# A change to a kernel

A Trainium2 kernel in Tile for eight cores. Each change is traced through the code before it is run; then its result is given, and at the end why.

## The inputs

From the reference program:

~~~python
kernel_name = 'mk_adaln_d1_jaxref_r8_0bcd7a'
~~~

The reference program's inputs, by name, type and shape, before any split over the cores:

~~~text
L0_attn_x: bfloat16 [2, 1024, 256]
L0_attn_W_qkvz: bfloat16 [12288, 256]
L0_attn_W_ba: bfloat16 [64, 256]
L0_attn_conv_w: bfloat16 [8192, 4]
L0_attn_dt_bias: bfloat16 [32]
L0_attn_A_log: bfloat16 [32]
L0_attn_norm_w: bfloat16 [128]
L0_attn_W_out: bfloat16 [256, 4096]
L0_ffn_gate_weight: bfloat16 [8, 256]
L0_ffn_gate_up_weights: bfloat16 [8, 352, 256]
L0_ffn_down_weights: bfloat16 [8, 256, 176]
L0_ffn_shared_gate_up: bfloat16 [704, 256]
L0_ffn_shared_down: bfloat16 [256, 352]
L0_c: bfloat16 [2, 256]
L0_wmod: bfloat16 [256, 1536]
~~~

## The kernel

This version passes the check below. Parts that the changes do not touch are left out, as marked.

~~~python
import math
import numpy as np
import ml_dtypes
import concourse.bass as bass
import concourse.tile as tile
from concourse import mybir
from concourse.kernels.custom_comms.mesh import (
    tile_mesh_allgather_device,
    tile_mesh_reducescatter_device,
)
F32 = mybir.dt.float32
BF = mybir.dt.bfloat16
U8 = mybir.dt.uint8
AF = mybir.ActivationFunctionType
OP = mybir.AluOpType
AX = mybir.AxisListType
ALL = ("core_a", "core_b", "hbm")
GROUPS = [list(range(8))]
def input_shard_spec():
    return {
        "L0_attn_W_qkvz": (ALL, None),
        "L0_attn_W_ba": (ALL, None),
        "L0_attn_dt_bias": (ALL,),
        "L0_attn_A_log": (ALL,),
        "L0_attn_W_out": (None, ALL),
    }
LEVELS = (2, 4, 8, 16, 32)
class PeClock:
    def __init__(self, eng):
        self.eng = eng
        self.t = 0.0
    def _add(self, k, m, n):
        c = max(n * 0.00052, 0.03)
        if k <= 64:
            c *= 0.5
        if m <= 64:
            c *= 0.5
        self.t += max(c, 0.009)
    def matmul(self, out, lhsT, rhs, **kw):
        n = 1
        for v in rhs.shape[1:]:
            n *= v
        self._add(lhsT.shape[0], lhsT.shape[1], n)
        return self.eng.matmul(out, lhsT, rhs, **kw)
    def transpose(self, out, in_, ident):
        self._add(in_.shape[0], in_.shape[1], in_.shape[0])
        return self.eng.transpose(out, in_, ident)
def _const_tables():
    p = np.arange(128)
    half = p // 64
    q = p % 64
    same = half[:, None] == half[None, :]
    ident = np.eye(128)
    ubd = same & (q[:, None] <= q[None, :])
    lbd = same & (q[:, None] > q[None, :])
    h0 = np.repeat((half == 0)[:, None], 128, 1)
    h1 = np.repeat((half == 1)[:, None], 128, 1)
    i = np.arange(64)
    neg = np.where(i[None, :] < q[:, None], -30000.0, 0.0)
    tri = (q[:, None] <= i[None, :])
    i64 = (q[:, None] == i[None, :])
    big = np.concatenate([ident, ubd, lbd, h0, h1, neg, tri, i64], axis=1).astype(ml_dtypes.bfloat16)
    masks = []
    for b in (1,) + LEVELS:
        blk = (q[:, None] // (2 * b) == i[None, :] // (2 * b))
        m = blk & ((q[:, None] // b) % 2 == 0) & ((i[None, :] // b) % 2 == 1)
        masks.append(m)
    m = np.stack(masks, axis=1).astype(np.uint8)
    flat = np.arange(1408) // 176
    sel = (flat[None, :] == np.arange(8)[:, None]).astype(ml_dtypes.bfloat16)
    return big, m.reshape(128, -1), sel
def kernel(tc: tile.TileContext, ins: dict, outs: list) -> None:
    nc = tc.nc
    V, A, G, T, SY = nc.vector, nc.scalar, nc.gpsimd, PeClock(nc.tensor), nc.sync
    x = ins["L0_attn_x"].rearrange("b s d -> (b s) d")
    wqkvz = ins["L0_attn_W_qkvz"]
    out = outs[0]
    big_np, mask_np, sel_np = _const_tables()
    big_d = nc.inline_tensor(big_np, name="cbig")
    mask_d = nc.inline_tensor(mask_np, name="cmask")
    sel_d = nc.inline_tensor(sel_np, name="csel")
    import contextlib
    es = contextlib.ExitStack()
    with es:
        cst = es.enter_context(tc.sbuf_pool(name="cst", bufs=1))
        gen = es.enter_context(tc.psum_pool(name="gen", bufs=2))
        tps = es.enter_context(tc.psum_pool(name="tps", bufs=1))
        rps = es.enter_context(tc.psum_pool(name="rps", bufs=1))
        gtp = es.enter_context(tc.sbuf_pool(name="gtp", bufs=1))
        sp = es.enter_context(tc.sbuf_pool(name="sp", bufs=2))
        kqp = es.enter_context(tc.sbuf_pool(name="kqp", bufs=3))
        stp = es.enter_context(tc.sbuf_pool(name="stp", bufs=2))
        tp1 = es.enter_context(tc.sbuf_pool(name="tp1", bufs=1))
        eap = contextlib.ExitStack()
        ap_ = eap.enter_context(tc.sbuf_pool(name="ap", bufs=1))
        esu = contextlib.ExitStack()
        su = esu.enter_context(tc.sbuf_pool(name="su", bufs=1))
        def gps(shape, dtype=F32):
            return gen.tile(shape, dtype, tag="p", name="p")
        def tb_(i, shape, dtype=F32):
            return tps.tile(shape, dtype, tag=f"t{i}", name=f"t{i}")
        trot = [0]
        def gpt(shape, dtype=F32):
            trot[0] = (trot[0] + 1) % 3
            return tb_(trot[0], shape, dtype)
        pid = SY.partition_id()
        A.preload_act_table_set("natural_log_exp_and_others")
        big = cst.tile([128, 832], BF, name="big")
# ... lines 109 to 116 left out
        xin = su.tile([128, 16, 256], BF, name="xin")
        wq = su.tile([128, 12, 256], BF, name="wq")
        wmod = su.tile([128, 2, 1536], BF, name="wmod")
        def ld_x(s):
            for b in range(2):
                i = b * 8 + 2 * s
                SY.dma_start(out=xin[:, i:i + 2, :], in_=x[i * 128:(i + 2) * 128, :].rearrange("(t p) d -> p t d", p=128))
        def ld_mod(j):
            A.dma_start(out=wmod[:, :, j * 512:(j + 1) * 512], in_=ins["L0_wmod"][:, j * 512:(j + 1) * 512].rearrange("(k p) o -> p k o", p=128))
        csb = cst.tile([2, 256], BF, name="csb")
        G.dma_start(out=csb[:], in_=ins["L0_c"][:, :])
# ... lines 128 to 132 left out
        cw = cst.tile([128, 2, 4, 4], BF, name="cw")
# ... lines 134 to 138 left out
        masks = cst.tile([128, 6, 64], U8, name="masks")
        G.dma_start(out=masks[:], in_=mask_d[:].rearrange("p (l i) -> p l i", l=6))
        wba = cst.tile([8, 256], BF, name="wba")
        G.dma_start(out=wba[:], in_=ins["L0_attn_W_ba"][:, :])
        dtb = cst.tile([128, 4], BF, name="dtb")
        alog = cst.tile([128, 4], BF, name="alog")
        G.dma_start(out=dtb[:], in_=ins["L0_attn_dt_bias"][:].partition_broadcast(128))
        G.dma_start(out=alog[:], in_=ins["L0_attn_A_log"][:].partition_broadcast(128))
        normw = cst.tile([128, 1], BF, name="normw")
        G.dma_start(out=normw[:], in_=ins["L0_attn_norm_w"][:].unsqueeze(1))
        wo = cst.tile([128, 2, 512], BF, name="wo")
        G.dma_start(out=wo[:], in_=ins["L0_attn_W_out"][:, :].rearrange("(k p) f -> p k f", p=128))
        for s in range(1, 4):
            ld_x(s)
        for j in (1, 2):
            ld_mod(j)
        ET = mybir.EngineType
        eman = contextlib.ExitStack()
        eman.enter_context(tc.manual_schedule(engines={ET.PE, ET.Activation, ET.DVE, ET.Pool}))
        eps5 = cst.tile([128, 1], F32, name="eps5")
        V.memset(eps5[:], 1e-5)
        epsk = cst.tile([128, 1], F32, name="epsk")
        V.memset(epsk[:], 1.28e-4)
        zero1 = cst.tile([128, 1], F32, name="zero1")
        V.memset(zero1[:], 0.0)
        one1 = cst.tile([128, 1], F32, name="one1")
        V.memset(one1[:], 1.0)
        half = cst.tile([128, 1], F32, name="half")
        V.memset(half[:], 0.5)
        mhalf = cst.tile([128, 1], F32, name="mhalf")
        V.memset(mhalf[:], -0.5)
        ones32 = cst.tile([128, 128], F32, name="ones32")
        V.memset(ones32[:], 1.0)
        ebase = cst.tile([128, 1], F32, name="ebase")
        V.memset(ebase[:], math.e)
        onesb = cst.tile([128, 1], BF, name="onesb")
        V.memset(onesb[:], 1.0)
        onesm = cst.tile([128, 128], F32, name="onesm")
        V.memset(onesm[:], 1.0 / 256.0)
        T1b = [cst.tile([128, 8, 2, 128], BF, name=f"T1b{i}") for i in range(2)]
        ATb = [cst.tile([128, 8, 2, 128], BF, name=f"ATb{i}") for i in range(2)]
        c32 = cst.tile([128, 2, 2], F32, name="c32")
        scf = cst.tile([128, 2, 2], F32, name="scf")
        sc = cst.tile([128, 2, 3, 2], BF, name="sc")
        def SC1():
            cps0 = gpt([128, 2, 2], BF)
            for kt in range(2):
                T.transpose(cps0[:, kt], csb[:, kt * 128:(kt + 1) * 128], big[0:2, 0:2])
            V.tensor_copy(c32[:], cps0[:])
            A.activation(scf[:], c32[:], AF.Exp, scale=-1.0)
        def SC2():
            V.tensor_scalar(scf[:], scf[:], 1.0, None, OP.add)
            V.reciprocal(scf[:], scf[:])
            V.tensor_tensor(out=scf[:], in0=scf[:], in1=c32[:], op=OP.mult)
            for j in range(3):
                V.tensor_copy(sc[:, :, j, :], scf[:])
                if j < 2:
                    V.tensor_tensor(out=scf[:], in0=scf[:], in1=sc[:, :, j, :], op=OP.subtract)
        mod = cst.tile([128, 6, 2, 2], F32, name="mod")
        modv = mod[:].rearrange("p a k b -> p (a k) b")
        def MODgen(j3):
            mps = gps([128, 4, 3, 2])
            for j in range(4):
                for kt in range(2):
                    T.matmul(mps[:, j].rearrange("p a b -> p (a b)"), wmod[:, kt, j3 * 512 + j * 128:j3 * 512 + (j + 1) * 128], sc[:, kt].rearrange("p a b -> p (a b)"), start=(kt == 0), stop=(kt == 1))
            mv3 = modv[:, j3 * 4:(j3 + 1) * 4]
            V.tensor_copy(mv3, mps[:, :, 2, :])
            V.tensor_tensor(out=mv3, in0=mv3, in1=mps[:, :, 1, :], op=OP.add)
            V.tensor_tensor(out=mv3, in0=mv3, in1=mps[:, :, 0, :], op=OP.add)
            for j in (1, 4):
                if j // 2 == j3:
                    V.tensor_scalar(mod[:, j], mod[:, j], 1.0, None, OP.add)
            for j in (2, 5):
                if j // 2 != j3:
                    continue
                mneg = cst.tile([128, 2, 2], F32, name=f"mneg{j}")
                V.tensor_scalar(mneg[:], mod[:, j], -1.0, None, OP.mult)
                V.tensor_tensor(out=mneg[:], in0=mneg[:], in1=mod[:, j], op=OP.max)
                V.tensor_scalar(mneg[:], mneg[:], 0.25, None, OP.max)
                msgn = cst.tile([128, 2, 2], F32, name=f"msgn{j}")
                V.tensor_scalar(msgn[:], mod[:, j], 0.0, 2.0, OP.is_ge, OP.mult)
                V.tensor_scalar(msgn[:], msgn[:], -1.0, None, OP.add)
                V.tensor_tensor(out=mod[:, j], in0=mneg[:], in1=msgn[:], op=OP.mult)
            yield
        WT = ap_.tile([128, 2, 1536], BF, name="WT")
        def WTR(g):
            for kt in range(2):
                ps = gps([128, 768], BF)
                for t in range(6):
                    T.transpose(ps[:, t * 128:(t + 1) * 128], wq[:, g * 6 + t, kt * 128:(kt + 1) * 128], ident)
                A.copy(WT[:, kt, g * 768:(g + 1) * 768], ps[:])
        diag = ap_.tile([128, 8, 4, 128], BF, name="diag")
        cw32 = cst.tile([128, 8, 4], F32, name="cw32")
        nexpA = cst.tile([128, 4], F32, name="nexpA")
        dtb32 = cst.tile([128, 4], F32, name="dtb32")
        WbaT = cst.tile([128, 2, 8], BF, name="WbaT")
        def SMALL():
            V.tensor_copy(cw32[:], cw[:].rearrange("p k c t -> p (k c) t"))
            V.tensor_copy(dtb32[:], dtb[:])
            A.activation(nexpA[:], alog[:], AF.Exp)
            V.tensor_scalar(nexpA[:], nexpA[:], -1.0, None, OP.mult)
            ps = gpt([128, 2, 8], BF)
            for kt in range(2):
                T.transpose(ps[:, kt, :], wba[:, kt * 128:(kt + 1) * 128], big[0:8, 0:8])
            V.tensor_copy(WbaT[:], ps[:])
        st6 = cst.tile([128, 16, 6], F32, name="st6")
        mv = cst.tile([128, 4, 4, 2], F32, name="mv")
        rstd = cst.tile([128, 4, 4], F32, name="rstd")
        hT = ap_.tile([128, 2, 16, 2, 64], BF, name="hT")
        xnp = esu.enter_context(tc.sbuf_pool(name="xnp", bufs=2))
        def STATS(s, js):
            for j in js:
                i = (j // 2) * 8 + 2 * s + j % 2
                V.bn_stats(st6[:, i, :], xin[:, i, :])
                V.bn_aggr(mv[:, s, j, :], st6[:, i, :])
        def RSTD(s):
            V.tensor_scalar(rstd[:, s], mv[:, s, :, 1], 1e-5, None, OP.add)
            G.tensor_tensor(out=rstd[:, s], in0=rstd[:, s], in1=mhalf[:].broadcast_to([128, 4]), op=OP.pow)
        def LNgen(s):
            xn = xnp.tile([128, 4, 256], BF, name="xn")
            for b in range(2):
                for k in range(2):
                    i = b * 8 + 2 * s + k
                    j = b * 2 + k
                    V.tensor_scalar(xn[:, j, :], xin[:, i, :], mv[:, s, j, 0:1], rstd[:, s, j:j + 1], OP.subtract, OP.mult)
            for kt in range(2):
                ps = gps([128, 2, 256], BF)
                for b in range(2):
                    for k in range(2):
                        T.transpose(ps[:, b, k * 128:(k + 1) * 128], xn[:, b * 2 + k, kt * 128:(kt + 1) * 128], ident)
                for b in range(2):
                    if b:
                        V.tensor_scalar(hT[:, kt, 4 * s:4 * s + 4, b, :], ps[:, b, :].rearrange("p (c t) -> p c t", c=4), mod[:, 1, kt, b:b + 1], mod[:, 0, kt, b:b + 1], OP.mult, OP.add)
                    else:
                        A.activation(hT[:, kt, 4 * s:4 * s + 4, b, :], ps[:, b, :].rearrange("p (c t) -> p c t", c=4), AF.Identity, bias=mod[:, 0, kt, b:b + 1], scale=mod[:, 1, kt, b:b + 1])
                yield
        beta = cst.tile([128, 32, 2], F32, name="beta")
        ghl = cst.tile([128, 2, 64], BF, name="ghl")
        ec = cst.tile([128, 4, 64], F32, name="ec")
        negeg = cst.tile([128, 64], F32, name="negeg")
        E = [cst.tile([128, 16, 64], BF, name=f"E{s}") for s in range(4)]
        def G1gen(s0, s1):
            n = 4 * (s1 - s0)
            us = slice(16 * s0, 16 * s1)
            bap = gps([128, n, 8])
            for c in range(n):
                for kt in range(2):
                    T.matmul(bap[:, c, :], hT[:, kt, 4 * s0 + c].rearrange("p b t -> p (b t)"), WbaT[:, kt, :], start=(kt == 0), stop=(kt == 1))
            ba = gtp.tile([128, n, 2, 2, 2], F32, name=f"ba{s0}")
# ... lines 288 to 290 left out
            A.activation(bb, bq, AF.Exp, scale=-1.0)
            V.tensor_scalar(bb, bb, 1.0, None, OP.add)
            V.reciprocal(bb, bb)
            ax = gtp.tile([128, n, 4], F32, name=f"ax{s0}")
            V.tensor_tensor(out=ax[:].rearrange("p c (k r) -> p c k r", k=2), in0=ba[:, :, :, 1, :], in1=dtb32[:].rearrange("p (k r) -> p k r", k=2).unsqueeze(1).broadcast_to([128, n, 2, 2]), op=OP.add)
            an = gtp.tile([128, n, 4], F32, name=f"an{s0}")
            V.tensor_scalar(an[:], ax[:], -1.0, None, OP.mult)
            V.tensor_tensor(out=an[:], in0=an[:], in1=ax[:], op=OP.min)
            A.activation(an[:], an[:], AF.Exp)
            A.activation(an[:], an[:], AF.Ln, bias=one1[:])
            V.tensor_scalar(ax[:], ax[:], 0.0, None, OP.max)
            V.tensor_tensor(out=an[:], in0=an[:], in1=ax[:], op=OP.add)
            V.tensor_tensor(out=an[:], in0=an[:], in1=nexpA[:].unsqueeze(1).broadcast_to([128, n, 4]), op=OP.mult)
            gg = an[:].rearrange("p c f -> p (c f)")
# ... lines 305 to 307 left out
        def G2gen(s0, s1):
# ... lines 309 to 311 left out
            def mk_rh(s):
                rh = rhs[s] = gtp.tile([128, 16, 64], BF, name=f"rh{s % 2}")
                (V if s == 0 else G).tensor_tensor(out=rh[:], in0=tri.unsqueeze(1).broadcast_to([128, 16, 64]), in1=ghl[:, 0, 16 * s:16 * s + 16].unsqueeze(2).broadcast_to([128, 16, 64]), op=OP.mult)
            for s in range(s0, min(s0 + 2, s1)):
                mk_rh(s)
# ... lines 317 to 332 left out
        nwn = cst.tile([128, 1], F32, name="nwn")
        WoT = cst.tile([128, 4, 256], BF, name="WoT")
        def DIAG(e, cs):
            for c in cs:
                for t in range(4):
                    e.tensor_scalar(diag[:, c, t, :], ident, cw32[:, c, t:t + 1], None, OP.mult)
        def WOgen():
            V.tensor_scalar(nwn[:], normw[:], -1.0, None, OP.mult)
            ps = gps([128, 4, 256], BF)
            for hd in range(4):
                for dt in range(2):
                    T.transpose(ps[:, hd, dt * 128:(dt + 1) * 128], wo[:, dt, hd * 128:(hd + 1) * 128], ident)
            V.tensor_scalar(WoT[:], ps[:], nwn[:], None, OP.mult)
            yield
        yT = cst.tile([128, 2, 4, 64], BF, name="yT")
        HALO = [cst.tile([128, 8, 2, 3], BF, name=f"halo{i}") for i in range(3)]
        XB, KQ, VT, ZS, KD, WTD, EPS2, PART = ({} for _ in range(8))
        XS = [None]
        done = {"W": set(), "C": set(), "T": set(), "D": set(), "CONV": set(), "V": set(), "Z": set()}
        def PROJgen(s):
            Xb = XB[s] = [tp1.tile([128, 2, 259], BF, name=f"Xb{c}") for c in range(8)]
            for c in (1, 0, 5, 4, 2, 3, 6, 7):
                if s == 0:
                    V.memset(Xb[c][:, :, 0:3], 0.0)
                else:
                    G.tensor_copy(Xb[c][:, :, 0:3], HALO[s - 1][:, c])
                wcol = (c // 4) * 768 + (c % 4) * 128
                ps = gps([128, 4, 2, 64])
                for kt in range(2):
                    T.matmul(ps[:], WT[:, kt, wcol:wcol + 128], hT[:, kt, 4 * s:4 * s + 4], start=(kt == 0), stop=(kt == 1))
                (V.tensor_copy if s == 0 and c % 2 == 0 else A.copy)(Xb[c][:, :, 3:259].rearrange("p b (c t) -> p c b t", c=4), ps[:])
                if s < 3:
                    G.tensor_copy(HALO[s][:, c], Xb[c][:, :, 256:259])
                yield
        def CONVgen(s):
            Xb = XB[s]
            kq = KQ[s] = [kqp.tile([128, 4, 2, 2, 64], BF, name=f"kq{k}") for k in range(2)]
            for k in range(2):
                for ty in (1, 0):
                    c = k * 4 + ty
                    ps = gps([128, 2, 256])
                    for t in range(4):
                        T.matmul(ps[:], diag[:, c, t, :], Xb[c][:, :, t:t + 256], start=(t == 0), stop=(t == 3))
                    A.activation(kq[k][:, :, 1 - ty], ps[:].rearrange("p b (c t) -> p c b t", c=4), AF.Silu)
                    if (k, ty) == (1, 0):
                        done["CONV"].add(s)
                    yield
        def Vgen(s):
            Xb = XB[s]
            while s >= 2 and s - 2 not in done["C"]:
                yield "wait"
            vt = VT[s] = sp.tile([128, 8, 2, 128], BF, name="vt")
            for c4 in range(4):
                ps = gps([128, 2, 2, 128])
                for k in range(2):
                    for r in range(2):
                        c = k * 4 + 2 + r
                        for t in range(4):
                            for b in range(2):
                                o0 = c4 * 64 + t
                                T.matmul(ps[b * 64:(b + 1) * 64, k, r, :], Xb[c][:, b, o0:o0 + 64], diag[:, c, t, :], start=(t == 0), stop=(t == 3))
                A.activation(vt[:, 2 * c4:2 * c4 + 2], ps[:], AF.Silu)
                yield
            done["V"].add(s)
        def Zgen(s):
            while s >= 2 and s - 2 not in done["D"]:
                yield "wait"
            zs = ZS[s] = sp.tile([128, 16, 128], BF, name="zs")
            for c4 in range(4):
                ps = gps([128, 2, 256])
                for k in range(2):
                    wcol = k * 768 + 512
                    for kt in range(2):
                        T.matmul(ps[:, k, :], hT[:, kt, 4 * s + c4].rearrange("p b t -> p (b t)"), WT[:, kt, wcol:wcol + 256], start=(kt == 0), stop=(kt == 1))
                A.activation(zs[:, 4 * c4:4 * c4 + 4].rearrange("p u d -> p (u d)"), ps[:].rearrange("p k f -> p (k f)"), AF.Silu)
                yield
            done["Z"].add(s)
        def second(ap, b):
            return ap.rearrange("p u (n t) -> p u n t", t=2 * b)[:, :, :, b:]
        def Tgen(s):
            kq = KQ[s]
            us = slice(16 * s, 16 * s + 16)
            sq = [tp1.tile([128, 4, 2, 2, 64], BF, name=f"sq{k}") for k in range(2)]
            for k in range(2):
                V.tensor_tensor(out=sq[k][:], in0=kq[k][:], in1=kq[k][:], op=OP.mult)
            X = tp1.tile([128, 8, 2, 64], BF, name="X")
# ... lines 419 to 427 left out
            KQs = tp1.tile([128, 8, 64], BF, name="KQs")
# ... lines 429 to 435 left out
            ss = tp1.tile([128, 8, 2], F32, name="ss")
            V.tensor_scalar(ss[:], ssp[:], 1.28e-4, None, OP.add)
            rk2 = tp1.tile([128, 8], F32, name="rk2")
            V.reciprocal(rk2[:], ss[:, :, 0])
            dinv = tp1.tile([128, 8], F32, name="dinv")
            G.tensor_tensor(out=dinv[:], in0=ss[:, :, 0], in1=half[:].broadcast_to([128, 8]), op=OP.pow)
            Xj = tp1.tile([128, 8, 2], F32, name="Xj")
            V.tensor_tensor(out=Xj[:], in0=beta[:, 8 * s:8 * s + 8, :], in1=rk2[:].unsqueeze(2).broadcast_to([128, 8, 2]), op=OP.mult)
            Xn = tp1.tile([128, 16], BF, name="Xn")
            V.tensor_scalar(Xn[:], Xj[:].rearrange("p q r -> p (q r)"), -1.0, None, OP.mult)
            E2 = tp1.tile([128, 8, 2, 64], BF, name="E2")
            V.tensor_tensor(out=E2[:].rearrange("p q r i -> p (q r) i"), in0=E[s][:], in1=Xn[:].unsqueeze(2).broadcast_to([128, 16, 64]), op=OP.mult)
            P = tp1.tile([128, 8, 2, 64], BF, name="P")
# ... lines 449 to 451 left out
            PT = tp1.tile([128, 8, 2, 64], BF, name="PT")
# ... lines 453 to 463 left out
            kT = sp.tile([128, 8, 128], BF, name="kT")
            for b in range(2):
                hb = slice(b * 64, (b + 1) * 64)
                (V.tensor_copy if b else A.copy)(PT[hb].rearrange("p q r i -> p (q r) i"), pst[b][hb])
            A.copy(kT[:], kps[:])
            yield
            AT = ATb[s % 2]
            kd = KD[s] = sp.tile([128, 8, 2, 128], BF, name="kd")
            kdsc = tp1.tile([128, 8, 2], F32, name="kdsc")
            eps2 = EPS2[s] = sp.tile([128, 8], F32, name="eps2")
            for li, b2 in enumerate(LEVELS):
                nb = 64 // (2 * b2)
                XT = tp1.tile([128, 8, 2, 64], BF, name="XT")
                Vs = tp1.tile([128, 8, 2, 32], BF, name="Vs")
# ... lines 478 to 513 left out
            for b in range(2):
                hb = slice(b * 64, (b + 1) * 64)
                (V if b else G).tensor_tensor(out=T1[hb, :, :, b * 64:(b + 1) * 64], in0=X[hb], in1=dinv[hb].unsqueeze(2).unsqueeze(3).broadcast_to([64, 8, 2, 64]), op=OP.mult)
            XE = sp.tile([128, 8, 2, 64], BF, name="XE")
            V.tensor_tensor(out=XE[:].rearrange("p q r i -> p (q r) i"), in0=X[:].rearrange("p q r i -> p (q r) i"), in1=negeg[:, us].unsqueeze(2).broadcast_to([128, 16, 64]), op=OP.mult)
            done["T"].add(s)
            XS[0] = (Wgen(s, kT, XE), T.t + 2.5)
            yield 0.0
        def Wgen(s, kT, XE):
            Wt = WTD[s] = sp.tile([128, 8, 2, 2, 64], BF, name="Wt")
            for hf in range(2):
                wp_ = [gps([128, 4, 2, 64]) for b in range(2)]
                for qq in range(4):
                    q = 4 * hf + qq
                    for b in range(2):
                        hb = slice(b * 64, (b + 1) * 64)
                        T.matmul(wp_[b][:, qq].rearrange("p r i -> p (r i)"), kT[hb, q, :], XE[hb, q].rearrange("p r i -> p (r i)"), start=True, stop=True)
                A.copy(Wt[:, 4 * hf:4 * hf + 4, 0], wp_[0][:])
                V.tensor_copy(Wt[:, 4 * hf:4 * hf + 4, 1], wp_[1][:])
                yield 1.0
            done["W"].add(s)
        SST = [None]
        def Cgen(s):
            kq, vt, kd, Wt, T1, AT = KQ[s], VT[s], KD[s], WTD[s], T1b[s % 2], ATb[s % 2]
            PART[s] = sp.tile([128, 2, 4, 2, 64], BF, name="part")
            for c4 in range(4):
                first = s == 0 and c4 == 0
                S = SST[0]
                Sn = stp.tile([128, 2, 2, 2, 128], BF, name="S")
                u = 16 * s + 4 * c4
                uo = rps.tile([128, 2, 2, 128], F32, name="UO")
                for k in range(2):
                    q = c4 * 2 + k
                    for r in range(2):
                        T.matmul(uo[:, k, r, :], T1[:, q, r, :], vt[:, q, r, :], start=(k == 0 and r == 0), stop=(first and k == 1 and r == 1))
                if not first:
                    rp = rps.tile([128, 2, 2, 128], F32, name="R0")
                    for k in range(2):
                        for b in range(2):
                            T.matmul(rp[b * 64:(b + 1) * 64, k], kq[k][:, c4, 1, b, :], S[:, b, k], start=True, stop=True)
                    Rs = tp1.tile([128, 4, 128], BF, name="Rs")
                    V.tensor_tensor(out=Rs[:], in0=rp[:].rearrange("p k r d -> p (k r) d"), in1=negeg[:, u:u + 4].unsqueeze(2).broadcast_to([128, 4, 128]), op=OP.mult)
                    for k in range(2):
                        for r in range(2):
                            for b in range(2):
                                T.matmul(uo[b * 64:(b + 1) * 64, k, r, :], Wt[:, c4 * 2 + k, b, r, :], S[:, b, k, r, :], start=False, stop=(k == 1 and r == 1))
                Us = tp1.tile([128, 2, 2, 128], BF, name="Us")
                A.copy(Us[:], uo[:])
                SG = []
                if not first:
                    for b in range(2):
                        Sg = tp1.tile([128, 4, 128], BF, name=f"Sg{b}")
                        G.tensor_tensor(out=Sg[:], in0=S[:, b].rearrange("p k r d -> p (k r) d"), in1=ec[:, 2 + b, u:u + 4].unsqueeze(2).broadcast_to([128, 4, 128]), op=OP.mult)
                        SG.append(Sg)
                yield
                sb = [rps.tile([128, 2, 2, 128], F32, name=f"R{1 - b}") for b in range(2)]
                for k in range(2):
                    q = c4 * 2 + k
                    for r in range(2):
                        for b in range(2):
                            hb = slice(b * 64, (b + 1) * 64)
                            T.matmul(sb[b][:, k, r, :], kd[hb, q, r, :], Us[hb, k, r, :], start=True, stop=True)
                for b in range(2):
                    so = Sn[:, b].rearrange("p k r d -> p (k r) d")
                    si = sb[b][:].rearrange("p k r d -> p (k r) d")
                    if first:
                        V.tensor_copy(so, si)
                    else:
                        V.tensor_tensor(out=so, in0=si, in1=SG[b][:], op=OP.add)
                for k in range(2):
                    q = c4 * 2 + k
                    for r in range(2):
                        T.matmul(uo[:, k, r, :], AT[:, q, r, :], Us[:, k, r, :], start=True, stop=first)
                        if not first:
                            T.matmul(uo[:, k, r, :], ident, Rs[:, 2 * k + r, :], start=False, stop=True)
                O = stp.tile([128, 4, 128], BF, name="O", bufs=3)
                A.copy(O[:].rearrange("p (k r) d -> p k r d", k=2), uo[:])
                SST[0] = Sn
                if c4 == 3:
                    done["C"].add(s)
                Ds.append(Dgen(s, c4, O))
                yield
        Ds = []
        def Dgen(s, c4, O):
            while s not in done["Z"]:
                yield
            zs, eps2, part = ZS[s], EPS2[s], PART[s]
            sqj = stp.tile([128, 128], BF, name="sqj")
            ms = stp.tile([128, 2, 2], F32, name="ms")
            mf = ms[:].rearrange("p q r -> p (q r)")
            for j in range(4):
                A.activation(sqj[:], O[:, j, :], AF.Square, accum_out=mf[:, j:j + 1])
            yield
            V.scalar_tensor_tensor(ms[:], ms[:], 1.0 / 128.0, eps2[:, 2 * c4:2 * c4 + 2].unsqueeze(2).broadcast_to([128, 2, 2]), OP.mult, OP.add)
            G.tensor_tensor(out=mf, in0=mf, in1=mhalf[:].broadcast_to([128, 4]), op=OP.pow)
            yield
            yield
            og = stp.tile([128, 4, 128], BF, name="og")
            for j in range(4):
                V.scalar_tensor_tensor(og[:, j, :], O[:, j, :], mf[:, j:j + 1], zs[:, 4 * c4 + j, :], OP.mult, OP.mult)
            yield
            oT = stp.tile([128, 4, 128], BF, name="oT")
            ps = gps([128, 4, 128], BF)
            for hd in range(4):
                T.transpose(ps[:, hd, :], og[:, hd, :], ident)
            A.copy(oT[:], ps[:])
            yield
            ps = gps([128, 2, 2, 64])
            for dt in range(2):
                for hd in range(4):
                    T.matmul(ps[:, dt].rearrange("p b t -> p (b t)"), WoT[:, hd, dt * 128:(dt + 1) * 128], oT[:, hd, :], start=(hd == 0), stop=(hd == 3))
            V.tensor_tensor(out=part[:, :, c4], in0=ps[:], in1=mod[:, 2].unsqueeze(3).broadcast_to([128, 2, 2, 64]), op=OP.mult)
            if c4 == 3:
                tile_mesh_reducescatter_device(tc, yT[:, :, s, :], part[:].rearrange("p d c b t -> p d (c b t)"), "R p t (S c) -> S p t c", replica_groups=GROUPS, op=OP.add)
                done["D"].add(s)
            yield
        W = {}
        def Fgen():
            gu = ins["L0_ffn_gate_up_weights"]
            gw = pools["wp"].tile([8, 256], BF, name="gw")
            G.dma_start(out=gw[:], in_=ins["L0_ffn_gate_weight"][:, :])
            sel = pools["wp"].tile([8, 11, 128], BF, name="sel")
            G.dma_start(out=sel[:], in_=sel_d[:].rearrange("e (t p) -> e t p", t=11))
            xm = pools["wp"].tile([128, 2, 256], BF, name="xm")
            xr = x.rearrange("(m t) d -> t m d", t=64)
            for s in range(4):
                SY.dma_start(out=xm[(s % 2) * 64:(s % 2) * 64 + 64, s // 2, :], in_=xr[:, bass.ds((pid % 2) * 16 + pid // 2 + 4 * s, 1), :].rearrange("t m d -> t (m d)"))
            fl = pools["wp"].tile([128, 1], F32, name="fl")
            flag_d = nc.inline_tensor(np.repeat((np.arange(8) % 2 == 1).astype(np.float32)[:, None], 128, 1), name="cflag")
            SY.dma_start(out=fl[:], in_=flag_d[bass.ds(pid, 1), :].rearrange("o p -> p o"))
            FT = pools["wp"].tile([128, 2, 2, 1792], BF, name="FT")
            DT = pools["wp"].tile([128, 14, 256], BF, name="DT")
            G.memset(FT[:, :, :, 1760:1792], 0.0)
            G.memset(DT[96:128, 13, :], 0.0)
            sgu = ins["L0_ffn_shared_gate_up"]
            for t in range(14):
                rw = pools["rawp"].tile([128, 2, 256], BF, name="rw")
                n = 96 if t == 13 else 128
                for h in range(2):
                    if t >= 11:
                        SY.dma_start(out=rw[0:n, h, :], in_=sgu[h * 352 + (t - 11) * 128:h * 352 + (t - 11) * 128 + n, :])
                        continue
                    f0 = t * 128
                    while f0 < (t + 1) * 128:
                        e = f0 // 176
                        f1 = min((t + 1) * 128, (e + 1) * 176)
                        r0 = h * 176 + f0 - e * 176
                        SY.dma_start(out=rw[f0 - t * 128:f1 - t * 128, h, :], in_=gu[e, r0:r0 + f1 - f0, :])
                        f0 = f1
                ps = gps([128, 2, 2, 128], BF)
                for kt in range(2):
                    for h in range(2):
                        T.transpose(ps[:, kt, h, 0:n], rw[0:n, h, kt * 128:(kt + 1) * 128], big[0:n, 0:n])
                A.copy(FT[:, :, :, t * 128:t * 128 + n], ps[:, :, :, 0:n])
                yield
            dwr = pools["wp"].tile([128, 2, 1760], BF, name="dwr", tag="big")
            dw = ins["L0_ffn_down_weights"]
            for dt in range(2):
                SY.dma_start(out=dwr[:, dt, 0:1408].rearrange("p (e f) -> p e f", e=8), in_=dw[:, dt * 128:(dt + 1) * 128, :].rearrange("e p f -> p e f"))
                SY.dma_start(out=dwr[:, dt, 1408:1760], in_=ins["L0_ffn_shared_down"][dt * 128:(dt + 1) * 128, :])
            for g0 in range(0, 14, 4):
                g1 = min(14, g0 + 4)
                ps = gps([128, 4, 256], BF)
                for t in range(g0, g1):
                    n = 96 if t == 13 else 128
                    for dt in range(2):
                        T.transpose(ps[0:n, t - g0, dt * 128:(dt + 1) * 128], dwr[:, dt, t * 128:t * 128 + n], ident)
# ... lines 681 to 686 left out
            gwT = pools["wp"].tile([128, 2, 8], F32, name="gwT")
# ... lines 688 to 691 left out
            xmT = pools["wp"].tile([128, 2, 256], BF, name="xmT")
# ... lines 693 to 697 left out
            modb = pools["wp"].tile([128, 3, 2], F32, name="modb")
            V.tensor_tensor(out=modb[:], in0=mod[:, 3:6, :, 1], in1=mod[:, 3:6, :, 0], op=OP.subtract)
            V.scalar_tensor_tensor(modb[:], modb[:], fl[:], mod[:, 3:6, :, 0], OP.mult, OP.add)
            W.update(FT=FT, DT=DT, gwT=gwT, xmT=xmT, modb=modb, sel=sel)
        def FFN(s0, s1, gp_, bp_, yp_):
# ... lines 703 to 707 left out
            def ft(shape, dtype, name):
                return pools["fp"].tile(shape, dtype, name=name + sx)
            x2 = ft([128, 2, n], F32, "x2")
            V.tensor_tensor(out=x2[:], in0=xmT[:, :, 64 * s0:64 * s1], in1=yT[:, :, s0:s1, :].rearrange("p a s t -> p a (s t)"), op=OP.add)
            yield
            mps = bp_([128, n])
# ... lines 714 to 723 left out
            for tt, (o, m) in enumerate(tiles):
                for dt in range(2):
                    T.matmul(vps[0:m, tt:tt + 1], xq[:, dt, o:o + m], onesm[:, 0:1], start=(dt == 0), stop=(dt == 1))
                rv = rsd[0:m, tt:tt + 1]
                V.tensor_scalar(rv, vps[0:m, tt:tt + 1], 1e-5, None, OP.add)
                G.tensor_tensor(out=rv, in0=rv, in1=mhalf[0:m], op=OP.pow)
            yield
# ... lines 731 to 739 left out
            for dt in range(2):
                V.tensor_scalar(xc[:, dt], xc[:, dt], modb[:, 1, dt:dt + 1], modb[:, 0, dt:dt + 1], OP.mult, OP.add)
            A.copy(h2[:], xc[:])
            yield
            lps = bp_([128, nt, 8])
            lg = ft([128, nt, 8], F32, "lg")
            CB, DL = [], []
            combT = ft([8, n], BF, "combT")
            for tt, (o, m) in enumerate(tiles):
# ... lines 749 to 751 left out
                m8 = ft([128, 8], F32, f"m8{tt}")
                V.max(m8[0:m], lg[0:m, tt, :])
                dl = ft([128, 8], F32, f"dl{tt}")
                V.tensor_scalar(dl[0:m], lg[0:m, tt], m8[0:m, 0:1], None, OP.subtract)
# ... lines 756 to 760 left out
            for tt, (o, m) in enumerate(tiles):
                m8, dl = DL[tt]
                sm = ft([128, 1], F32, f"sm{tt}")
                V.tensor_reduce(sm[0:m], dl[0:m], AX.X, OP.add)
                V.reciprocal(sm[0:m], sm[0:m])
                mk = ft([128, 8], F32, f"mk{tt}")
                V.tensor_scalar(mk[0:m], lg[0:m, tt, :], m8[0:m, 1:2], sm[0:m], OP.is_ge, OP.mult)
                cb = ft([128, 8], BF, f"cb{tt}")
                V.tensor_tensor(out=cb[0:m], in0=mk[0:m], in1=dl[0:m], op=OP.mult)
# ... lines 770 to 777 left out
            act = pools["wp"].tile([128, 14, n], BF, name="act" + sx, tag="big" if n > 64 else "act1")
            ng = 512 // (2 * n)
            groups = [(a, min(a + ng, 11)) for a in range(0, 11, ng)] + [(a, min(a + ng, 14)) for a in range(11, 14, ng)]
            for t0, t1 in groups:
# ... lines 782 to 787 left out
                sg = pools["fpp"].tile([128, ng, n], BF, name="sg" + sx)
                A.activation(sg[:, 0:k], gp[:, 0:k, 0, :], AF.Silu)
                if t0 < 11:
# ... lines 791 to 793 left out
                    sg2 = pools["fpp"].tile([128, ng, n], BF, name="sg2" + sx)
# ... lines 795 to 800 left out
            for dt in range(2):
                for t in range(14):
                    T.matmul(yp[:, dt], DT[:, t, dt * 128:(dt + 1) * 128], act[:, t, :], start=(t == 0), stop=(t == 13))
                V.scalar_tensor_tensor(y2[:, dt], yp[:, dt], modb[:, 2, dt:dt + 1], x2[:, dt], OP.mult, OP.add)
            yield
            rows = min(n, 128)
# ... lines 807 to 814 left out
            allf = pools["wp"].tile([rows, 8, nt * 256], BF, name="allf" + sx, tag="big" if n > 64 else "allf1")
# ... lines 816 to 822 left out
        def run(g):
            for _ in g:
                pass
        def adv(g):
            try:
                return next(g)
            except StopIteration:
                return "done"
        fz = cst.tile([128, 512], BF, name="fz")
        V.memset(fz[:], 0.0)
        def fill(n):
            fp_ = rps.tile([128, 512], F32, name="R1")
            for _ in range(n):
                T.matmul(fp_[:], fz[:, 0:128], fz[:], start=True, stop=True)
        fill(12)
        SC1()
        fill(6)
        SC2()
        for j in range(4):
            STATS(0, (j,))
        RSTD(0)
        WTR(0)
        fill(4)
        run(MODgen(0))
        fill(3)
        SMALL()
        run(LNgen(0))
        DIAG(V, (1, 0, 5, 4))
        WTR(1)
        fill(3)
        run(G1gen(0, 1))
        pg = PROJgen(0)
        for _ in range(4):
            adv(pg)
            fill(1)
        fill(4)
        run(G2gen(0, 1))
        fill(3)
        STATS(1, range(4))
        RSTD(1)
        run(CONVgen(0))
        for s in range(2, 4):
            STATS(s, range(4))
            RSTD(s)
        DIAG(V, (2, 3, 6, 7))
        for tl in (ATb[0], T1b[0], ATb[1], T1b[1]):
            G.memset(tl[:], 0.0)
        eman.close()
        def plan():
            yield from pg
            yield from LNgen(1)
            yield from Vgen(0)
            for s in range(2, 4):
                yield from LNgen(s)
            yield from G1gen(1, 4)
            p1 = PROJgen(1)
            g2 = G2gen(1, 4)
            for i in range(5):
                next(p1)
                yield
            next(g2)
            yield
            yield from p1
            yield from g2
            yield from CONVgen(1)
            yield from Zgen(0)
            yield from MODgen(1)
            yield from MODgen(2)
            yield from WOgen()
            esu.close()
            yield from Vgen(1)
            yield from Zgen(1)
            for s in range(2, 4):
                yield from PROJgen(s)
                yield from CONVgen(s)
                yield from Vgen(s)
                yield from Zgen(s)
            eap.close()
            pools["wp"] = es.enter_context(tc.sbuf_pool(name="wp", bufs=1, reuse_waits="tile"))
            pools["rawp"] = es.enter_context(tc.sbuf_pool(name="rawp", bufs=3, reuse_waits="tile"))
            pools["fp"] = es.enter_context(tc.sbuf_pool(name="fp", bufs=1, reuse_waits="tile"))
            pools["fpp"] = es.enter_context(tc.sbuf_pool(name="fpp", bufs=2, reuse_waits="tile"))
            yield from Fgen()
        pools = {}
        with tc.manual_schedule(engines={ET.PE, ET.Activation, ET.DVE}):
            DEF = {"T": 1.3, "C": 1.5, "D": 1.2, "X": 1.2, "P": 0.4, "W": 1.0}
            cur = {"T": None, "C": None, "W": None, "X": None, "P": [plan(), T.t]}
            nxt = {"T": 0, "C": 0}
            pend = []
            X1 = None
            alt = 0
            while len(done["D"]) < 4 or pend or Ds:
                for g in Ds:
                    pend.append([g, T.t + 1.2])
                Ds.clear()
                if XS[0] is not None:
                    cur["W"] = list(XS[0])
                    XS[0] = None
                if cur["T"] is None and nxt["T"] < 4 and nxt["T"] in done["CONV"] and (nxt["T"] < 2 or nxt["T"] - 2 in done["C"]):
                    cur["T"] = [Tgen(nxt["T"]), T.t + 0.5]
                    nxt["T"] += 1
                if cur["C"] is None and nxt["C"] < 4 and nxt["C"] in done["W"] and nxt["C"] in done["V"]:
                    cur["C"] = [Cgen(nxt["C"]), T.t + 0.6]
                    nxt["C"] += 1
                if cur["X"] is None and X1 is None and 2 in done["D"] and nxt["T"] > 3 and cur["T"] is None and "modb" in W:
                    X1 = FFN(0, 3, gpt, gpt, gpt)
                    cur["X"] = [X1, T.t + 6.0]
                order = [("T", cur["T"]), ("W", cur["W"]), ("C", cur["C"])]
                rest = [("D", d) for d in pend[:3]]
                if alt % 2:
                    order += [("P", cur["P"])] + rest + [("X", cur["X"])]
                else:
                    order += rest + [("X", cur["X"]), ("P", cur["P"])]
                order = [(k, e) for k, e in order if e is not None]
                pick = next(((k, e) for k, e in order if e[1] <= T.t), None)
                if pick is None:
                    pick = min(order, key=lambda ke: ke[1][1])
                    T.t = max(T.t, pick[1][1])
                k, e = pick
                if k in "DXP":
                    alt += 1
                r = adv(e[0])
                if r == "done":
                    if k == "D":
                        pend.remove(e)
                    else:
                        cur[k] = None
                else:
                    e[1] = T.t + (r if isinstance(r, float) else DEF[k])
            pl = cur["P"][0] if cur["P"] is not None else iter(())
            run(pl)
            if X1 is None:
                X1 = FFN(0, 3, gpt, gpt, gpt)
            run(X1)
        run(FFN(3, 4, gpt, gpt, gpt))
~~~

## The check

Each version is built for the chip and then run in the instruction-level simulator with its race detector on. The run must end, and the outputs must be finite and agree with the reference within bounds. A version can fail by a data race, a semaphore race, a deadlock, NaN or inf, wrong values, a read of memory that it has not written, or a refusal by the build. The simulator fills memory that was never written with NaN and refuses most reads of bytes that still belong to an earlier tile. Tile gives a tile its slot at its first write; tiles of one tag take their slots in the order in which the code first writes them, while other ready work may be reordered; a deadlock over slots is found when the kernel is built. The race detector takes semaphore waits and drains, with what follows from them, as order. Queue order serves between TensorE's matmuls and transposes, except in the row-tile case below; on another engine it does not order a compute instruction's write after an earlier compute instruction's read, whatever the distance. It also counts as data races, when nothing orders them, two engines on one PSUM bank and 32-partition quadrant, reads included; two matmuls from different row tiles of one tiling mode into one bank and quadrant; and two Pool instructions in which different Q7 cores both read or both write the same 16 partitions, the cores being counted from each operand's start partition. A wait on an engine's compute instruction covers its earlier compute instructions. Most reads of SBUF or PSUM bytes last written under another tensor's name are refused, padding included.

## Change 1, to the kernel above

~~~diff
--- before.py
+++ after.py
@@ -29,12 +29,17 @@
     def __init__(self, eng):
         self.eng = eng
         self.t = 0.0
+        self.mode = None
     def _add(self, k, m, n):
         c = max(n * 0.00052, 0.03)
         if k <= 64:
             c *= 0.5
         if m <= 64:
             c *= 0.5
+        mode = (k <= 64, m <= 64)
+        if mode != self.mode:
+            c += 0.11
+        self.mode = mode
         self.t += max(c, 0.009)
     def matmul(self, out, lhsT, rhs, **kw):
         n = 1
@@ -205,20 +210,21 @@
             V.tensor_copy(mv3, mps[:, :, 2, :])
             V.tensor_tensor(out=mv3, in0=mv3, in1=mps[:, :, 1, :], op=OP.add)
             V.tensor_tensor(out=mv3, in0=mv3, in1=mps[:, :, 0, :], op=OP.add)
+            me = V if j3 == 0 else G
             for j in (1, 4):
                 if j // 2 == j3:
-                    V.tensor_scalar(mod[:, j], mod[:, j], 1.0, None, OP.add)
+                    me.tensor_scalar(mod[:, j], mod[:, j], 1.0, None, OP.add)
             for j in (2, 5):
                 if j // 2 != j3:
                     continue
                 mneg = cst.tile([128, 2, 2], F32, name=f"mneg{j}")
-                V.tensor_scalar(mneg[:], mod[:, j], -1.0, None, OP.mult)
-                V.tensor_tensor(out=mneg[:], in0=mneg[:], in1=mod[:, j], op=OP.max)
-                V.tensor_scalar(mneg[:], mneg[:], 0.25, None, OP.max)
+                me.tensor_scalar(mneg[:], mod[:, j], -1.0, None, OP.mult)
+                me.tensor_tensor(out=mneg[:], in0=mneg[:], in1=mod[:, j], op=OP.max)
+                me.tensor_scalar(mneg[:], mneg[:], 0.25, None, OP.max)
                 msgn = cst.tile([128, 2, 2], F32, name=f"msgn{j}")
-                V.tensor_scalar(msgn[:], mod[:, j], 0.0, 2.0, OP.is_ge, OP.mult)
-                V.tensor_scalar(msgn[:], msgn[:], -1.0, None, OP.add)
-                V.tensor_tensor(out=mod[:, j], in0=mneg[:], in1=msgn[:], op=OP.mult)
+                me.tensor_scalar(msgn[:], mod[:, j], 0.0, 2.0, OP.is_ge, OP.mult)
+                me.tensor_scalar(msgn[:], msgn[:], -1.0, None, OP.add)
+                me.tensor_tensor(out=mod[:, j], in0=mneg[:], in1=msgn[:], op=OP.mult)
             yield
         WT = ap_.tile([128, 2, 1536], BF, name="WT")
         def WTR(g):
@@ -586,7 +592,7 @@
                         T.matmul(uo[:, k, r, :], AT[:, q, r, :], Us[:, k, r, :], start=True, stop=first)
                         if not first:
                             T.matmul(uo[:, k, r, :], ident, Rs[:, 2 * k + r, :], start=False, stop=True)
-                O = stp.tile([128, 4, 128], BF, name="O", bufs=3)
+                O = stp.tile([128, 4, 128], BF, name="O", bufs=6)
                 A.copy(O[:].rearrange("p (k r) d -> p k r d", k=2), uo[:])
                 SST[0] = Sn
                 if c4 == 3:
@@ -598,8 +604,8 @@
             while s not in done["Z"]:
                 yield
             zs, eps2, part = ZS[s], EPS2[s], PART[s]
-            sqj = stp.tile([128, 128], BF, name="sqj")
-            ms = stp.tile([128, 2, 2], F32, name="ms")
+            sqj = stp.tile([128, 128], BF, name="sqj", bufs=1)
+            ms = stp.tile([128, 2, 2], F32, name="ms", bufs=6)
             mf = ms[:].rearrange("p q r -> p (q r)")
             for j in range(4):
                 A.activation(sqj[:], O[:, j, :], AF.Square, accum_out=mf[:, j:j + 1])
@@ -608,11 +614,11 @@
             G.tensor_tensor(out=mf, in0=mf, in1=mhalf[:].broadcast_to([128, 4]), op=OP.pow)
             yield
             yield
-            og = stp.tile([128, 4, 128], BF, name="og")
+            og = stp.tile([128, 4, 128], BF, name="og", bufs=3)
             for j in range(4):
                 V.scalar_tensor_tensor(og[:, j, :], O[:, j, :], mf[:, j:j + 1], zs[:, 4 * c4 + j, :], OP.mult, OP.mult)
             yield
-            oT = stp.tile([128, 4, 128], BF, name="oT")
+            oT = stp.tile([128, 4, 128], BF, name="oT", bufs=3)
             ps = gps([128, 4, 128], BF)
             for hd in range(4):
                 T.transpose(ps[:, hd, :], og[:, hd, :], ident)
~~~

### Trace

1. Hunks in order.
 - `PeClock`: new field `mode = (k <= 64, m <= 64)`; `c += 0.11` on a change. It touches only `T.t`.
 - `MODgen`: `me = V if j3 == 0 else G`. The +1 on `mod[:, 4]` and the chains on `mneg2`, `msgn2`, `mneg5`, `msgn5`, `mod[:, 2]`, `mod[:, 5]` move to Pool.
 - `Cgen`: tag `O` goes from 3 to 6 slots.
 - `Dgen`: `sqj` 2 to 1, `ms` 2 to 6, `og` 2 to 3, `oT` 2 to 3.

2. Clock. `self.mode` is set in `__init__` before any `_add`, and `lhsT.shape[0]`, `lhsT.shape[1]` are already read. `T.t` never enters an instruction. It does decide `pick = next(((k, e) for k, e in order if e[1] <= T.t), None)`, so the order in which generators emit on PE, Activation and DVE changes. Those engines are under `manual_schedule`. Every ordering assumption between generators therefore has to hold by a guard or by margin.

3. Pool legality. The operands are `mod`, `mneg`, `msgn`, all `cst.tile`, thus SBUF. The PSUM tile `mps` is read only by the three lines that stay on V: `V.tensor_copy(mv3, mps[:, :, 2, :])` and the two adds. The Trainium skill's PSUM page bars GpSimd from PSUM, and no moved line touches it. Shapes are `[128, 2, 2]` fp32 from partition 0, immediates only, one `is_ge` followed by `mult`. All partition starts are 0, so each Q7 core works on its own 16 partitions in every one of these instructions; no cross-core overlap arises.

4. Values. j3=1 covers rows 4 to 7 of `modv`, that is a=2,3; `j=2` gives 2//2=1 and runs. j3=2 covers a=4,5; `j=4` and `j=5` run. j3=0 covers a=0,1 and keeps V for `j=1`. The arithmetic per entry is unchanged: max(-m, m), floor 0.25, sign 2*(m>=0)-1, product. No value moves.

5. Ordering of the moved writes. The V writes of `mv3` precede the G reads, and the G write of `mod[:, 2]` precedes the V read `in1=mod[:, 2]...` in `Dgen`. Both are tracked tile accesses across engines, so Tile emits the semaphores. Question: can `Dgen` be emitted before `MODgen(1)`, now that the order shifts? `Dgen` spins on `while s not in done["Z"]`. `Zgen(0)` executes `done["Z"].add(s)` after its last yield, and then returns into `yield from MODgen(1)` in the same `next`. `MODgen(1)` runs its whole body before its only yield. So `mod[:, 2]` is emitted in the very step that sets the flag, whatever the clock says. `modb` reads `mod[:, 3:6]` in `Fgen`, later in the same plan than `MODgen(2)`.

6. Pool's queue is not in the second `manual_schedule` set, so its ready work may be reordered. Apart from one another, the moved ops wait only on earlier DVE instructions, and later DVE instructions wait on them; `mneg`/`msgn` have their own names in `cst`, so no slot wait is added. No cycle.

7. `sqj`, one slot. Its only accesses are four `A.activation(sqj[:], ...)` with no yield between them. The next tile's first write is a later Activation instruction. The release rests on an earlier one in the same order, so the wait is satisfiable. Nobody reads `sqj`. Tile's wait orders write after write.

8. `ms`, `og`, `oT`. `rest = [("D", d) for d in pend[:3]]` lets at most three `Dgen` be past their start, and an entry leaves only when done. Three live `og` and three live `oT` fit three slots; three live `ms` fit six. When a fourth starts, one has finished and emitted all its reads. These hold for any clock.

9. `O`. Chunk n+6 is written by `A.copy(O[:]...)`, and it needs the `og` reads of some chunk that holds one of the six slots, normally chunk n, emitted earlier. First trip: `Cgen(0)` makes chunks 0 to 3 in four slots even if `Zgen(0)` is late; formerly chunk 3 already needed the `og` reads of one of chunks 0 to 2. Middle: chunk 6 is the third of `Cgen(1)`, which needs W(1), hence T(1), hence CONV(1), after which the plan goes straight to `Zgen(0)`. T(1) then spans many steps at 1.3 each. Last: chunk 15 needs a slot back, normally through chunk 9's `og`. C spends at least 3.0 of clock delay per chunk, while three parallel `Dgen` of seven steps at 1.2 take about 2.8 per chunk. Under load the `alt` rotation still offers D every other low pick. This is margin, not proof, but it is twice what the earlier count gave.

10. Other tiles across generators. `vt`: `s - 2 not in done["C"]` holds back `Vgen`. `zs`: `done["D"]` holds back `Zgen`. `kd`, `Wt`, `kT`, `T1b`, `ATb`: T(s) starts only with `nxt["T"] - 2 in done["C"]`. `kq` has three slots, and CONV(3) follows Zgen(2), which needs D(0). `Xb` is reused only inside the sequential plan. `gen`'s two PSUM slots: each printed user writes and evacuates within one step, including `Wgen`'s pair.

11. `eps2` is left: two slots, and T(2) may start with C(0) done while D(0,3) has yet to read `eps2`. The write in `Tgen` is left out. T(2) also needs `done["CONV"]` for 2, which in the plan follows Zgen(0), MODgen, WOgen, Vgen(1), Zgen(1) and PROJgen(2): over twenty P steps that alternate with D. The hazard is timing-only, and the added 0.11 shifts it slightly.

12. Space. `O` +3072 B, `og` and `oT` +1024 B each, `ms` +4 small tiles, `sqj` -256 B: about 5 KiB per partition. Parts of `FFN` and `Tgen` are left out, so the total cannot be formed. This stays a residual risk of refusal.

13. Weighing. Values are unchanged, the Pool ops are legal, and the new slot counts, `sqj`'s one slot aside, loosen or match the three-deep `Dgen` window. Remaining risks are a slot deadlock from the shifted order (`O`, `eps2`) and then space. The riskiest new access is the Pool write of `mod[:, 2]` against the DVE read in `Dgen`; `done["Z"].add(s)` followed in the same step by `yield from MODgen(1)` closes it. The forecast is a pass.

Verdict before the run: it passes the check (chance of passing: 77 in 100).

### Result

The version was refused by the build.

~~~text
AssertionError: tensor_tensor on nc.gpsimd: max with in0 dt.float32, in1 dt.float32 and out dt.float32 has no Pool-engine datapath: with a floating-point out the Pool engine runs only pow, or add, subtract and mult on floating-point inputs (neuron-cc: NCC_IBIR766 "the Pool engine only supports pow/add/subtract/mult for float TensorTensor", or NCC_IXCG966 / NCC_IXCG083 when in0 is a 32- or 64-bit integer); use nc.vector.tensor_tensor
~~~

## Trying a fix

The message names a `tensor_tensor` on `nc.gpsimd` with operation max and dt.float32 for in0, in1 and out. With a floating-point output, Pool takes only pow, add, subtract and mult there. Change 1 set `me = V if j3 == 0 else G`, so in `MODgen(1)` for j=2 and `MODgen(2)` for j=5 the line `me.tensor_tensor(out=mneg[:], in0=mneg[:], in1=mod[:, j], op=OP.max)` goes to Pool. It is built first for j=2. Step 3 checked memory and partitions but not the operation. A repair has to take this one maximum off Pool. Vector ran it before with the same tiles, and one line serves both j. The other moved `tensor_tensor` is a mult, and the other printed `G.tensor_tensor` calls use mult or pow, so they stay.

~~~diff
--- before.py
+++ after.py
@@ -220,5 +220,5 @@
                 mneg = cst.tile([128, 2, 2], F32, name=f"mneg{j}")
                 me.tensor_scalar(mneg[:], mod[:, j], -1.0, None, OP.mult)
-                me.tensor_tensor(out=mneg[:], in0=mneg[:], in1=mod[:, j], op=OP.max)
+                V.tensor_tensor(out=mneg[:], in0=mneg[:], in1=mod[:, j], op=OP.max)
                 me.tensor_scalar(mneg[:], mneg[:], 0.25, None, OP.max)
                 msgn = cst.tile([128, 2, 2], F32, name=f"msgn{j}")
~~~

The refused maximum now runs on Vector, the engine it had before the change. Tile orders it after Pool's negation and before Pool's floor at 0.25, and no new slot is used, so no cycle arises. The refusal may have hidden others: Pool's `tensor_scalar` with max or `is_ge` is still unproved, as are the larger `stp` tags, about 5 KiB per partition, and the shifted order. A pass remains likelier than not. Chance of passing: 77 in 100.

The patched version passed the check.

The run confirms that the build takes the rest of the moved chain on Pool, `tensor_scalar` with `max` and `is_ge` included, and that the slots and the space fit together. It does not prove each slot count alone, and the patched version was not run on a chip. The patch cures the fault. It gives up one moved line, built once for j=2 and once for j=5, which on Vector now waits for Pool's negation. The printed code shows no other place to mend.

## Why change 1 failed

The deciding rule comes from the message: which operations Pool can run depends on the instruction and its dtypes, and a maximum between two floating-point tensors is outside its set. The same operation against an immediate is another instruction, `tensor_scalar`, and the runs show that the build accepts it there. Before the change the whole chain was written on `V`, so no such instruction was asked of Pool.

On a chip. The build refuses this version, so no program exists and nothing reaches a chip.

The trace in hindsight. Step 3 went wrong. Under the heading of Pool legality it checked that the operands lie in SBUF and that partition starts are 0, and the only operation pair it named was `is_ge` with `mult`. Its "immediates only" is false of the two moved `tensor_tensor` calls, which take a second tensor. Step 4 even lists "max(-m, m)" but treats it purely as arithmetic.

The printed kernel gave a cue: the Pool `tensor_tensor` calls in the printed lines use `OP.pow` or `OP.mult`, and `OP.max` between tensors stood on `V`. That was a reason to test the new operation. Step 13's "the Pool ops are legal" rested on the gap.

Steps 5, 7 and 8 hold by the printed code. In step 12, 3072 + 1024 + 1024 + 4 × 16 − 256 gives 4928 B before padding, so "about 5 KiB" stands. The patched version passed with those slot counts and with the shifted order, so the risks that step 13 put first, slots and space, did not come about in the run.

To carry over. When a change moves an elementwise instruction to Pool, check each operation against the dtypes it runs on, besides memory and partitions: a floating-point `tensor_tensor` there takes only pow, add, subtract and mult, so a `max` between fp32 tensors must stay on the Vector engine.
